# Light-head products and weighted parts of the attention phase moved from GpSimd to VectorE

A Trainium2 kernel in raw Bass, reviewed for correctness before it was run.

## The reference

~~~python
import numpy as np
import jax
import jax.numpy as jnp
def _softmax(x, axis=-1):
    return jax.nn.softmax(x, axis=axis)
def _gelu(x):
    return jax.nn.gelu(x, approximate=True)
def _silu(x):
    return jax.nn.silu(x)
def _sigmoid(x):
    return jax.nn.sigmoid(x)
def _layernorm(x, axis=-1, eps=1e-05):
    m = jnp.mean(x, axis=axis, keepdims=True)
    v = jnp.var(x, axis=axis, keepdims=True)
    return (x - m) / jnp.sqrt(v + eps)
def _scatter_add(tgt, idx, src, axis=0):
    return tgt.at[idx].add(src)
def _segment_sum(src, seg, n):
    return jax.ops.segment_sum(src, seg, n)
kernel_name = 'mk_macaron_d1_jaxref_r8_d56d55'
def setup_inputs(seed: int=0):
    np.random.seed(seed)
    _w = jnp.asarray
    def _L0_attn_setup():
        import jax, jax.numpy as jnp
        import numpy as np
        import math
        N_EMBD = 128
        N_HEAD = 16
        BLOCK_SIZE = 128
        B, T = (4, 128)
        key = jax.random.key(seed)
        ks = jax.random.split(key, 7)
        C = N_EMBD
        return {'x': jax.random.normal(ks[0], (B, T, C), dtype=jnp.float32), 'Wqk': jax.random.normal(ks[1], (C, 2 * C), dtype=jnp.float32) * 0.02, 'bqk': jnp.zeros((2 * C,), dtype=jnp.float32), 'Wgate': jax.random.normal(ks[2], (C, N_HEAD), dtype=jnp.float32) * 0.02, 'bgate': jnp.zeros((N_HEAD,), dtype=jnp.float32), 'Wproj': jax.random.normal(ks[3], (C, C), dtype=jnp.float32) * 0.02, 'bproj': jnp.zeros((C,), dtype=jnp.float32)}
    _L0_attn_in = _L0_attn_setup()
    def _L0_ffn_setup():
        import jax, jax.numpy as jnp
        import numpy as np
        B, T, D, E = (4, 128, 128, 8)
        HD = 4 * D
        key = jax.random.key(seed)
        k1, k2, k3, k4 = jax.random.split(key, 4)
        std = 0.5 * D ** (-0.5)
        bound = 3.0 ** 0.5 * std
        x = jax.random.normal(k1, (B, T, D), dtype=jnp.float32)
        router_w = jax.random.normal(k2, (E, D), dtype=jnp.float32) * 0.02
        expert_fc = jax.random.uniform(k3, (E, D, HD), dtype=jnp.float32, minval=-bound, maxval=bound)
        expert_proj = jax.random.normal(k4, (E, D, HD), dtype=jnp.float32) * 0.02
        return {'x': x, 'router_w': router_w, 'expert_fc': expert_fc, 'expert_proj': expert_proj}
    _L0_ffn_in = _L0_ffn_setup()
    _d = {'L0_attn_x': _L0_attn_in['x'], 'L0_attn_Wqk': _L0_attn_in['Wqk'], 'L0_attn_bqk': _L0_attn_in['bqk'], 'L0_attn_Wgate': _L0_attn_in['Wgate'], 'L0_attn_bgate': _L0_attn_in['bgate'], 'L0_attn_Wproj': _L0_attn_in['Wproj'], 'L0_attn_bproj': _L0_attn_in['bproj'], 'L0_ffn_router_w': _L0_ffn_in['router_w'], 'L0_ffn_expert_fc': _L0_ffn_in['expert_fc'], 'L0_ffn_expert_proj': _L0_ffn_in['expert_proj']}
    _x0 = _d['L0_attn_x']
    _d['L0_attn_x'] = jax.random.normal(jax.random.fold_in(jax.random.key(seed), 1), (8, 512, 128), dtype=_x0.dtype)
    del _x0
    return _d
def reference(L0_attn_x, L0_attn_Wqk, L0_attn_bqk, L0_attn_Wgate, L0_attn_bgate, L0_attn_Wproj, L0_attn_bproj, L0_ffn_router_w, L0_ffn_expert_fc, L0_ffn_expert_proj):
    def _L0_attn_ref(x, Wqk, bqk, Wgate, bgate, Wproj, bproj):
        import jax, jax.numpy as jnp
        import numpy as np
        import math
        N_EMBD = 128
        N_HEAD = 16
        BLOCK_SIZE = 128
        B, T = (4, 128)
        Bx, Tx, C = x.shape
        H = N_HEAD
        D = C // H
        windows = jnp.array([max(4, BLOCK_SIZE // 2 ** h) for h in range(H)], dtype=jnp.int32)
        qk = x @ Wqk + bqk
        q, k = jnp.split(qk, 2, axis=-1)
        v = k
        q = q.reshape(Bx, Tx, H, D).transpose(0, 2, 1, 3)
        k = k.reshape(Bx, Tx, H, D).transpose(0, 2, 1, 3)
        v = v.reshape(Bx, Tx, H, D).transpose(0, 2, 1, 3)
        i = jnp.arange(Tx)[:, None]
        j = jnp.arange(Tx)[None, :]
        mask = (j <= i)[None] & (j > i - windows[:, None, None])
        att = jnp.einsum('bhtd,bhsd->bhts', q, k) * (1.0 / math.sqrt(D))
        att = jnp.where(mask[None], att, -jnp.inf)
        att = jax.nn.softmax(att, axis=-1)
        out = jnp.einsum('bhts,bhsd->bhtd', att, v)
        combined = out.transpose(0, 2, 1, 3)
        gates = jax.nn.softmax(x @ Wgate + bgate, axis=-1)
        gated = (combined * gates[..., None]).reshape(Bx, Tx, C)
        return gated @ Wproj + bproj
    def _L0_ffn_ref(x, router_w, expert_fc, expert_proj):
        import jax, jax.numpy as jnp
        import numpy as np
        B, T, D, E = (4, 128, 128, 8)
        HD = 4 * D
        logits = jnp.einsum('btd,ed->bte', x, router_w)
        probs = jax.nn.softmax(logits, axis=-1)
        expert_ids = jnp.argmax(probs, axis=-1)
        mask = jax.nn.one_hot(expert_ids, E, dtype=x.dtype)
        h = jnp.einsum('btd,edh->ebth', x, expert_fc)
        h = jnp.square(jax.nn.relu(h))
        out_e = jnp.einsum('ebth,edh->ebtd', h, expert_proj)
        output = jnp.einsum('ebtd,bte->btd', out_e, mask)
        return output
    x = L0_attn_x
    x = x + 0.5 * _L0_ffn_ref(_layernorm(x, axis=-1), L0_ffn_router_w, L0_ffn_expert_fc, L0_ffn_expert_proj)
    x = x + _L0_attn_ref(_layernorm(x, axis=-1), L0_attn_Wqk, L0_attn_bqk, L0_attn_Wgate, L0_attn_bgate, L0_attn_Wproj, L0_attn_bproj)
    x = x + 0.5 * _L0_ffn_ref(_layernorm(x, axis=-1), L0_ffn_router_w, L0_ffn_expert_fc, L0_ffn_expert_proj)
    return x
_drawn_inputs = setup_inputs
def setup_inputs(seed=0):
    import zlib
    import numpy as np
    out = dict(_drawn_inputs(seed))
    spreads = {'L0_attn_bqk': (0.0, 0.8), 'L0_attn_bgate': (0.0, 0.8), 'L0_attn_bproj': (0.0, 0.1)}
    factors = {'L0_attn_Wqk': 8.0, 'L0_attn_Wgate': 8.0, 'L0_attn_Wproj': 8.0}
    for name, (base, spread) in spreads.items():
        noise = np.random.default_rng([zlib.crc32(name.encode()), seed]).standard_normal(out[name].shape)
        drawn = base * np.exp(spread * noise) if base else spread * noise
        out[name] = jnp.asarray(drawn.astype(out[name].dtype))
    for name, factor in factors.items():
        out[name] = (out[name] * factor).astype(out[name].dtype)
    return out
~~~

## The kernel before

This version passed the check below.

Parts that the change does not touch are left out, as marked.

~~~python
import concourse.bass as bass
from concourse import mybir
from contextlib import ExitStack
B, T, C = 8, 512, 128
N_TILES = B * T // 128
N_HEADS, HEAD = 16, 8
WINDOWS = [max(4, 128 // 2 ** h) for h in range(N_HEADS)]
DENSE = 4
LIGHT = N_HEADS - DENSE
LC = LIGHT * HEAD
SHIFTS = 4
E, HID = 8, 512
KT = HID // 128
SEG = ((slice(0, 12), slice(12, N_TILES)), (slice(0, 20), slice(20, N_TILES)))
SEG_TILES = [[s.stop - s.start for s in segs] for segs in SEG]
MOST = max(max(n) for n in SEG_TILES)
NBS = [[n + E - 1 for n in ns] for ns in SEG_TILES]
BLOCK0 = [(0, n[0]) for n in NBS]
NB = sum(NBS[0])
SCALE = HEAD ** -0.5
EPS = 1e-5
BIG = 1e30
NP = NB // 2
CROSS = [n[0] // 2 for n in NBS]
LQ, DK, LK, GL = 0, LC, LC + DENSE * HEAD, LC + C
QKG = LC + C + N_HEADS
UNITS = 7
RG = 2
GROUPS = N_TILES // RG
LN1 = (slice(0, 6), slice(6, 12), slice(12, 22), slice(22, N_TILES))
LN2 = (slice(0, 12), slice(12, 20), slice(20, N_TILES))
LN_TILES = max(s.stop - s.start for s in (*LN1, *LN2))
OUT_BANK = (2, 6)
ROW = 2 * C + 1
NO_TOKEN = 2.0
PAD = 8
PREV = [min(w, 128) for w in WINDOWS[:DENSE]]
SCORE_AT = []
for h in range(DENSE):
    SCORE_AT.append((h // 2, 0 if h % 2 == 0 else 128 + PREV[h - 1]))
BANK_COLS = [sum(128 + PREV[h] for h in (0, 1)), sum(128 + PREV[h] for h in (2, 3))]
SLOTS = DENSE + 2
SIDE = [sum(PREV[1:h]) for h in range(DENSE)]
CONST = {"ident": 128, "below": 128, "first_of_ties": E, "block_no": max(max(n) for n in NBS), "full_blocks": MOST,
# ... lines 45 to 49 left out
CONST_COLS = _at
SOON = CONST_AT["mask_first"][0]
def macaron(nc, x_in, w_qkg, b_qkg, w_q4, w_k4, b_q4, b_k4, w_proj, b_proj, w_router, w_fc, w_out, consts, out):
    f32, bf16, i32, u32 = mybir.dt.float32, mybir.dt.bfloat16, mybir.dt.int32, mybir.dt.uint32
    ALU, ACT, AX = mybir.AluOpType, mybir.ActivationFunctionType, mybir.AxisListType
    ds = bass.ds
    ctx = ExitStack()
    with ctx:
        def sb(name, shape, dt=f32):
            return ctx.enter_context(nc.sbuf_tensor(name, shape, dt))
        def sem(name):
            return ctx.enter_context(nc.semaphore(name))
        bank = [ctx.enter_context(nc.psum_tensor(f"bank{i}", [128, 512], f32)) for i in range(8)]
# ... lines 63 to 66 left out
        P = late[:, N_TILES * C:].rearrange("p (u s k) -> p u s k", u=2, k=128)
# ... lines 68 to 139 left out
        PT = sb("PT", [128, 2, SLOTS, 128])
# ... lines 141 to 152 left out
        rows_d = nc.dram_tensor("rows_d", [NB * 128, C], f32, kind="Internal")
        late_rows_d = nc.dram_tensor("late_rows_d", [NB * 128, ROW], f32, kind="Internal")
        y_d = nc.dram_tensor("y_d", [NB * 128, C], f32, kind="Internal")
        k_d = nc.dram_tensor("k_d", [PAD + B * T, LC], f32, kind="Internal")
# ... lines 157 to 228 left out
        FILL = 8
        EARLY_OUT = 6
        LATE = ((0, 8), (8, NBS[1][0]), (NBS[1][0], NB))
# ... lines 232 to 253 left out
        def normalise_batch(eng, i):
# ... lines 255 to 261 left out
            eng.tensor_tensor(xb[:, :, :], xn[:, ds(i * 4, 4), :],
                              rstd[:, ds(i * 4, 4)].unsqueeze(2).to_broadcast([128, 4, C]), ALU.mult).then_inc(xb_s, 1)
        def light_products(eng, i, u):
            lq = qkg[:, u, :, LQ:LQ + LC]
            eng.wait_ge(ks_s[u], (i // 2 + 1) * 32 * SHIFTS)
# ... lines 267 to 270 left out
            eng.tensor_tensor(prod[:, :, :, :], ks[:, u, :, :, :],
                              lq.unsqueeze(1).to_broadcast([128, SHIFTS, 4, LC]), ALU.mult).then_inc(lprod_s, 1)
        def light_parts(eng, i, u):
            eng.wait_ge(lp_s, i + 1)
            eng.tensor_tensor(part4[:, :, :, :].rearrange("p s t d -> p (s t) d"),
# ... lines 276 to 311 left out
                if f:
                    a, b = LATE[k]
                    sp.dma_start(xid[:, a:b, :], late_rows_d[a * 128:b * 128, C:].rearrange("(n p) c -> p n c", p=128)
                                 ).then_inc(xid_s[k], 16)
            def store(f, j, v):
                if f:
                    return
                sp.wait_ge(y_s, 2 * j + v + 1)
                sp.dma_start(y_d[ds(j * 256 + v * 128, 128), :], ys[:, v, :]).then_inc(st_s[v], 16)
            def ffn(f):
                def step(j, first=False, last=False):
                    if not first:
                        store(f, j - 1, 1)
                    if not last:
                        sp.wait_ge(px_s, j + (NP * f + 2))
                        load(f, j + 2)
                    store(f, j, 0)
                sp.wait_ge(scat_s[0], 16 * placed(f, 0))
                load(f, 0)
                load_late(f, 0)
                sp.wait_ge(px_s, NP * f + 1)
                load(f, 1)
                load_late(f, 1)
                step(0, first=True)
                with sp.Fori(1, CROSS[f] - 2) as j:
                    step(j)
                sp.wait_ge(scat_s[1], 16 * placed(f, 1))
                load_late(f, 2)
                with sp.Fori(CROSS[f] - 2, NP - 2) as j:
                    step(j)
                step(NP - 2, last=True)
                step(NP - 1, last=True)
                store(f, NP - 1, 1)
            def keys(i, u):
                sp.wait_ge(qkg_s, 2 * i + 2)
                sp.dma_start(k_d[ds(i * T + PAD, T), :].rearrange("(t p) c -> p t c", p=128),
                             qkg[:, u, :, LK:LK + LC]).then_inc(kw_s, 16)
                sp.wait_ge(kw_s, i * 16 + 16)
                for s in range(SHIFTS):
                    sp.dma_start(ks[:, u, s, :, :],
                                 k_d[ds(i * T + (PAD + s + 1 - SHIFTS), T), :].rearrange("(t p) c -> p t c", p=128)
                                 ).then_inc(ks_s[u], 16)
                for s in range(SHIFTS):
                    sp.dma_start(ks4[:, u, s, :, :],
                                 k_d[ds(i * T + (PAD + s + 1 - 2 * SHIFTS), T), 0:HEAD].rearrange(
                                     "(t p) c -> p t c", p=128)).then_inc(ks_s[u], 16)
                for h in range(1, DENSE):
                    sp.dma_start(v_side[SIDE[h]:SIDE[h] + PREV[h], u, :, (h - 1) * HEAD:h * HEAD],
                                 qkg[128 - PREV[h]:128, u, 0:3, DK + h * HEAD:DK + (h + 1) * HEAD]
                                 ).then_inc(v_side_s[u], 16)
            ffn(0)
            sp.wait_ge(zero_s, 48)
            sp.wait_ge(no_row_s, 1)
            for i in range(B):
                keys(i, i % 2)
                a, b = i * FILL, min((i + 1) * FILL, NB)
                if a < b:
                    sp.dma_start(late_rows_d[a * 128:b * 128, :].rearrange("(p n) c -> p n c", p=128),
                                 no_token.unsqueeze(1).to_broadcast([128, b - a, ROW])).then_inc(no_token_s, 16)
            ffn(1)
            sp.wait_ge(out_s, 16 * NB)
        @block.gpsimd
        def _(pool):
            pool.memset(yg[:, 0:NP, :], 0.0).then_inc(cleared_s, 1)
            pool.memset(ones[:, :], 1.0).then_inc(cleared_s, 1)
            pool.memset(minus_half[:, :], -0.5).then_inc(cleared_s, 1)
            pool.memset(P[:, :, :, :], 0.0).then_inc(cleared_s, 1)
            pool.memset(v_side[:, :, :, :], 0.0).then_inc(cleared_s, 1)
            pool.memset(den_side[:, :, :, :], 0.0).then_inc(cleared_s, 1)
            pool.memset(sc[:, :, :, :], -BIG).then_inc(cleared_s, 1)
            def scatter(f, h, tiles, steps):
                pool.wait_ge(norm_s, steps)
                pool.wait_ge(slot_s, 2 * f + h + 1)
                for t in range(tiles.start, tiles.stop):
                    pool.indirect_dma_start(
                        out=(late_rows_d if f else rows_d)[:, :],
                        out_offset=bass.IndirectOffsetOnAxis(ap=slot[:, t:t + 1].bitcast(u32), axis=0),
                        in_=rows[:, t, :] if f else xn[:, t, :], in_offset=None).then_inc(scat_s[h], 16)
            def put_out(blocks):
                for b in blocks:
                    pool.wait_ge(y_s, 2 * NP + b + 1)
                    pool.indirect_dma_start(
                        out=out_rows, out_offset=bass.IndirectOffsetOnAxis(ap=xid[:, b, C:C + 1].bitcast(u32), axis=0),
                        in_=xid[:, b, 0:C], in_offset=None, bounds_check=B * T - 1, oob_is_err=False).then_inc(out_s, 16)
            def gather(h):
                for v in range(2):
                    pool.wait_ge(st_s[v], 16 * (CROSS[0] + 1 if h == 0 else NP))
                for t in range(SEG[0][h].start, SEG[0][h].stop):
                    pool.indirect_dma_start(
                        out=yg[:, t, :], out_offset=None, in_=y_d[0:(BLOCK0[0][h] + NBS[0][h]) * 128, :],
                        in_offset=bass.IndirectOffsetOnAxis(ap=slot[:, t:t + 1].bitcast(u32), axis=0)
                    ).then_inc(gath_s[t // 4], 16)
            def squares(n, tiles):
                pool.wait_ge(cent_s, n + 1)
                pool.wait_ge(var_s, n)
                pool.tensor_tensor(sq[:, 0:len_of(tiles), :], xn[:, tiles, :], xn[:, tiles, :], ALU.mult).then_inc(sq_s, 1)
            def centre(tiles):
                pool.wait_ge(mean_s, 1)
                pool.tensor_tensor(xn[:, tiles, :], x[:, tiles, :],
                                   rowsum[:, tiles].unsqueeze(2).to_broadcast([128, len_of(tiles), C]), ALU.add
                                   ).then_inc(cent_s, 1)
            def add_output_bias(n, tiles):
                pool.wait_ge(att_w_s, 16 * 8)
                pool.wait_ge(cent_s, n + 1)
                pool.tensor_tensor(x[:, tiles, :], x[:, tiles, :],
                                   bproj[:, :].unsqueeze(1).to_broadcast([128, len_of(tiles), C]), ALU.add).then_inc(bias_s, 1)
            def roots(k, tiles):
                pool.wait_ge(eps_s, k)
                pool.tensor_tensor(rstd[:, tiles], var[:, tiles], minus_half[:, 0:len_of(tiles)], ALU.pow).then_inc(root_s, 1)
            def window(i):
                if i > 0:
                    light_products(pool, i, i % 2)
                if i in (1, 3):
                    roots(i // 2 + 1, LN2[i // 2 + 1])
                if i + 2 < B:
                    normalise_batch(pool, i + 2)
                if i == 1:
                    centre(LN2[2])
                    squares(6, LN2[2])
                if 3 <= i < 7:
                    roots(i, batch(i - 3))
                    normalise(pool, 1, (root_s, i), batch(i - 3))
                if i == 2:
                    add_output_bias(6, slice(LN2[1].start, N_TILES))
                if i + 1 < B:
                    light_parts(pool, i, i % 2)
            pool.wait_ge(zero_s, 48)
            scatter(0, 0, SEG[0][0], 1)
            scatter(0, 1, SEG[0][1], 2)
            gather(0)
            squares(4, LN2[0])
            normalise_batch(pool, 0)
            gather(1)
            add_output_bias(4, LN2[0])
            for i in range(B):
                window(i)
            pool.wait_ge(no_token_s, 16 * -(-NB // FILL))
            scatter(1, 0, slice(0, 16), 6)
            scatter(1, 0, batch(4), 7)
            put_out(range(0, EARLY_OUT))
            normalise(pool, 1, (rstd_s, len(SEG[0]) + 3), SEG[1][1])
            scatter(1, 1, SEG[1][1], 8)
            put_out(range(EARLY_OUT, NB))
        @block.scalar
        def _(act):
            act.preload_act_table(ACT.Exp)
            def squares(n, tiles, at=0):
                act.wait_ge(cent_s, n + 1)
                if at == 0 and n:
                    act.wait_ge(var_s, n)
                act.activation(sq[:, at:at + len_of(tiles), :], xn[:, tiles, :], ACT.Square).then_inc(sq_s, 1)
            def square_sums(n, tiles):
                act.wait_ge(cent_s, n + 1)
                act.wait_ge(var_s, n)
                for t in range(tiles.start, tiles.stop):
                    ins = act.activation(sq[:, t - tiles.start, :], xn[:, t, :], ACT.Square, accum_out=var[:, t:t + 1])
                ins.then_inc(var_s, 1)
            def route_copy(f, g, banks):
                m = GROUPS * f + g
                act.wait_ge(rt_px_s, m + 1)
                if m >= 2:
                    act.wait_ge(logit_s, m - 1)
                act.activation(rT[:, m % 2, :], bank[banks[g % 2]][:, 0:RG * 128], ACT.Copy).then_inc(rt_T_s, 1)
            def copy_rows(f, j, v):
                if v == 0:
                    act.wait_ge(px_s, j + (NP * f + 1))
                act.activation(xT[:, v, :], bank[5][:, v * 128:(v + 1) * 128], ACT.Copy).then_inc(xT_s, 1)
            its_expert = [act.alloc_register(f"expert_of_block{v}") for v in range(2)]
            def load_expert(j, v):
                act.reg_load(its_expert[v], expert[0:1, ds(2 * j + v, 1)])
            def copy_weights(v):
                e = act.snap(its_expert[v], min_val=0, max_val=E - 1)
                act.activation(fcb[:, v, :], fc[:, ds(e, 1), :].rearrange("p e h -> p (e h)"), ACT.Copy)
            def squares_of(f, j, v):
                act.wait_ge(r_s, 2 * j + (2 * NP * f + v + 1))
                block_h = hT[:, v, :, :].rearrange("p k c -> p (k c)")
                act.activation(block_h, block_h, ACT.Square).then_inc(hT_s, 1)
            def ffn_step(f, j, left=2):
                if left == 0:
                    squares_of(f, j, 0)
                    squares_of(f, j, 1)
                    return
                act.wait_ge(h_s, 2 * j + (2 * NP * f + 1))
                copy_weights(0)
                squares_of(f, j, 0)
                load_expert(j + 1, 1)
                copy_rows(f, j + 1, 0)
                act.wait_ge(h_s, 2 * j + (2 * NP * f + 2))
                copy_weights(1)
                copy_rows(f, j + 1, 1)
                if left > 1:
                    load_expert(j + 2, 0)
                squares_of(f, j, 1)
            def ffn(f, work, before=()):
                for v in range(2):
                    load_expert(0, v)
                    if f and v:
                        act.wait_ge(proj_s, B)
                    copy_weights(v)
                load_expert(1, 0)
                for w in before:
                    w()
                for v in range(2):
                    copy_rows(f, 0, v)
                for lo, hi in runs(0, NP - 2, work):
                    for w in work.get(lo, ()):
                        w()
                    if hi > lo + 1:
                        with act.Fori(lo, hi) as j:
                            ffn_step(f, j)
                    else:
                        ffn_step(f, lo)
                ffn_step(f, NP - 2, left=1)
                ffn_step(f, NP - 1, left=0)
            def copy_batch(i):
                act.wait_ge(a_px_s, i + 1)
                act.activation(xnT[:, i % 2, :], bank[6][:, :], ACT.Copy).then_inc(a_xT_s, 1)
            def copy_queries(i, heads):
                act.wait_ge(q_s, i + 1)
                for h in heads:
                    act.activation(qT[:, i % 2, h, :], bank[7][:, :], ACT.Identity, bias=bq4s[:, h:h + 1],
                                   scale=const("head_scale")[:, h:h + 1]).then_inc(qkT_s, 1)
            def copy_keys(i):
                act.wait_ge(k_s, i + 1)
                act.activation(kT[:, i % 2, :], bank[6][:, :], ACT.Identity, bias=bk4[:, 0:1]).then_inc(qkT_s, 1)
            def dense_probs(i, n):
                act.wait_ge(nmax_s, UNITS * i + n + 1)
                if n == 1 and i:
                    act.wait_ge(pt_s, UNITS * i)
                t, heads = unit(n)
                rows = P[:, t % 2, :, :].rearrange("p s k -> p (s k)")
                for h, a0, w in heads:
                    s, to = bank[(n + i) % 2], 128 * (h + 1)
                    if 0 < h and 128 < w:
                        side = 128 * (SLOTS - 1) + SIDE[h]
                        act.activation(rows[:, side:side + w - 128], s[:, a0:a0 + w - 128], ACT.Exp,
# ... lines 548 to 605 left out
            act.wait_ge(ffn_w_s, 32)
            ffn(0, {CROSS[0] - 2: [lambda: act.wait_ge(slot_s, 2)]})
            act.wait_ge(att_w_s, 16 * 8)
            act.activation(bq4s[:, :], bq4[:, :], ACT.Copy, scale=SCALE).then_inc(bq_s, 1)
# ... lines 610 to 621 left out
            act.wait_ge(slot_s, 3)
            ffn(1, {0: [lambda: square_sums(13, batch(B - 2))], 1: [lambda: square_sums(14, batch(B - 1))],
                    CROSS[1] - 2: [lambda: act.wait_ge(slot_s, 4)]},
                before=[lambda: route_copy(1, 14, (2, 4)), lambda: route_copy(1, 15, (2, 4))])
        @block.vector
        def _(dve):
# ... lines 628 to 725 left out
                dve.wait_ge(py_s, 2 * j + (2 * NP * f + v + 1))
                made = bank[OUT_BANK[f] + v][:, 0:128]
                if f:
                    rest = xid[:, ds(2 * j + v, 1), 0:C]
                    nc.vector.scalar_tensor_tensor(rest, made.unsqueeze(1), 0.5, rest, ALU.mult, ALU.add).then_inc(y_s, 1)
                    return
                if not fresh:
                    dve.wait_ge(st_s[v], j * 16)
                nc.vector.tensor_copy(ys[:, v, :], made).then_inc(y_s, 1)
            def ffn_step(f, j, first=False, second=False, between=()):
                relu(f, j, 0)
                if not first:
                    copy_out(f, j - 1, 1, fresh=second and f == 0)
                for w in between:
                    w()
                relu(f, j, 1)
                copy_out(f, j, 0, fresh=first and f == 0)
            def ffn(f, work):
                for lo, hi in runs(0, NP, {0, 1, *work}):
                    if hi > lo + 1:
                        with dve.Fori(lo, hi) as j:
                            ffn_step(f, j)
                    else:
                        between, after = work.get(lo, ((), ()))
                        ffn_step(f, lo, lo == 0, lo == 1, between)
                        for w in after:
                            w()
                copy_out(f, NP - 1, 1)
            def residual(tiles, n):
                for g in range(tiles.start // 4, tiles.stop // 4):
                    dve.wait_ge(gath_s[g], 64)
                nc.vector.scalar_tensor_tensor(x[:, tiles, :], yg[:, tiles, :], 0.5, x[:, tiles, :],
                                               ALU.mult, ALU.add).then_inc(xres_s, 1)
                dve.wait_ge(xres_s, n)
            def add_bias(i, k):
                dve.wait_ge(qkg_p_s, 2 * i + k + 1)
                nc.vector.tensor_tensor(qkg[:, i % 2, 2 * k:2 * k + 2, :],
                                        bank[5][:, 0:2 * QKG].rearrange("p (t c) -> p t c", t=2),
                                        bqkg[:, :].unsqueeze(1).to_broadcast([128, 2, QKG]), ALU.add).then_inc(qkg_s, 1)
            def dense_max(i, n):
                dve.wait_ge(s_s, UNITS * i + n + 1)
                t, heads = unit(n)
                s = bank[(n + i) % 2]
                if n == 0:
                    mx = nc.vector.tensor_reduce(nmax[:, 0, :], s[:, :].rearrange("p (h k) -> p h k", h=DENSE),
                                                 AX.X, ALU.max, negate=True)
                else:
                    for h, a0, w in heads:
                        mx = nc.vector.tensor_reduce(nmax[:, t, h:h + 1], s[:, a0:a0 + w], AX.X, ALU.max, negate=True)
                mx.then_inc(nmax_s, 1)
            def light_sums(i):
                dve.wait_ge(lprod_s, i + 1)
                nc.vector.tensor_reduce(sc[:, 0:SHIFTS, :, 0].rearrange("p s t -> p (s t)"),
                                        prod4[:, :, :, :].rearrange("p s t d -> p (s t) d"), AX.X, ALU.add)
                step(nc.vector.tensor_reduce(sc[:, SHIFTS:, :, :].rearrange("p s t h -> p (s t) h"),
                                             prod[:, :, :, :].rearrange("p s t (h d) -> p (s t) h d", d=HEAD),
                                             AX.X, ALU.add))
                step(nc.vector.tensor_tensor(sc[:, :, 0, :], sc[:, :, 0, :],
                                             const("light_mask").rearrange("p (s h) -> p s h", s=8), ALU.add))
            def light_scores(i):
                scm_s = scm[:, :].rearrange("p (s a) -> p s a", s=8)
                sc_s = sc[:, :, :, :].rearrange("p s t h -> p s (t h)")
                step(nc.vector.tensor_reduce(lmax[:, :], sc_s.rearrange("p s a -> p a s"), AX.X, ALU.max))
                nc.vector.tensor_tensor(scm_s, sc_s, lmax[:, :].unsqueeze(1).to_broadcast([128, 8, 4 * LIGHT]),
                                        ALU.subtract).then_inc(lsc_s, 1)
            def gate_logits(i):
                g = qkg[:, i % 2, :, GL:]
                dve.wait_ge(qkg_s, 2 * i + 2)
                if i:
                    dve.wait_ge(ge_s, i)
                step(nc.vector.tensor_reduce(gmax[:, :], g, AX.X, ALU.max))
                nc.vector.tensor_tensor(gl[:, :, :], g, gmax[:, :].unsqueeze(2).to_broadcast([128, 4, N_HEADS]),
                                        ALU.subtract).then_inc(gl_s, 1)
            def over_d(a):
                return a.unsqueeze(a.ndim).to_broadcast(list(a.shape) + [HEAD])
            def light_outputs(i):
                dve.wait_ge(lpart_s, i + 1)
                nc.vector.tensor_reduce(o4[:, :], part4[:, :, :, :].rearrange("p s t d -> p (t d) s"), AX.X, ALU.add)
                nc.vector.tensor_reduce(den[:, i % 2, :, DENSE:], pl4.rearrange("p s t h -> p t h s"), AX.X, ALU.add)
                step(nc.vector.tensor_reduce(osh[:, :, :].rearrange("p t c -> p (t c)"),
                                             part[:, :, :, :].rearrange("p s t c -> p (t c) s"), AX.X, ALU.add))
                step(nc.vector.tensor_tensor(osh[:, :, 0:HEAD], osh[:, :, 0:HEAD],
                                             o4[:, :].rearrange("p (t d) -> p t d", d=HEAD), ALU.add))
            def gate(i):
                u = i % 2
                dve.wait_ge(ge_s, i + 1)
                step(nc.vector.tensor_reduce(gsum[:, :], ge[:, u, :, :], AX.X, ALU.add))
                dve.wait_ge(p_s, probs_after(i, UNITS - 1))
                step(nc.vector.tensor_tensor(den[:, u, :, 0:DENSE], den[:, u, :, 0:DENSE], den_side[:, u, :, :], ALU.add))
                step(nc.vector.tensor_tensor(dg[:, :, :], den[:, u, :, :],
                                             gsum[:, :].unsqueeze(2).to_broadcast([128, 4, N_HEADS]), ALU.mult))
                step(nc.vector.reciprocal(rc[:, :, :], dg[:, :, :]))
                step(nc.vector.tensor_tensor(fac[:, :, :], ge[:, u, :, :], rc[:, :, :], ALU.mult))
                if i:
                    dve.wait_ge(gp_s, i)
                nc.vector.tensor_tensor(gated[:, :, DENSE * HEAD:].rearrange("p t (h d) -> p t h d", d=HEAD),
                                        osh[:, :, :].rearrange("p t (h d) -> p t h d", d=HEAD),
                                        over_d(fac[:, :, DENSE:]), ALU.mult)
                dve.wait_ge(pv_s, 4 * i + 4)
                nc.vector.tensor_tensor(gated[:, :, 0:DENSE * HEAD].rearrange("p t (h d) -> p t h d", d=HEAD),
                                        bank[4][:, 0:4 * DENSE * HEAD].rearrange("p (t h d) -> p t h d", t=4, d=HEAD),
                                        over_d(fac[:, :, 0:DENSE]), ALU.mult).then_inc(gated_s, 1)
            def attended(i):
                dve.wait_ge(proj_s, i + 1)
                dve.wait_ge(bias_s, 1 if i < LN2[0].stop // 4 else 2)
                nc.vector.tensor_tensor(x[:, ds(i * 4, 4), :], bank[7][:, :].rearrange("p (t c) -> p t c", t=4),
                                        x[:, ds(i * 4, 4), :], ALU.add).then_inc(att_s, 1)
            def half_attended(i):
                dve.wait_ge(att_s, i)
            besides = {
                (0, 2): lambda: light_products(nc.vector, 0, 0),
                (0, 0): lambda: residual(LN2[1], 4), (0, 1): lambda: row_sums(LN2[1]), (0, 3): lambda: centre(LN2[1]),
                (0, 5): lambda: variance(5, LN2[1]), (0, 6): lambda: scaled_variance(5, LN2[1]),
                (1, 1): lambda: residual(LN2[2], 5), (1, 2): lambda: (row_sums(LN2[2]), means(LN2[2])),
                (2, 1): lambda: variance(6, LN2[2]), (2, 4): lambda: scaled_variance(6, LN2[2]),
                (6, 4): lambda: choose(1, 0, 2),
                (6, 6): lambda: (count_blocks(1, 0, 2), place_blocks(1, 0)),
                (7, 1): lambda: place_tokens(1, 0, 2),
                (B - 1, 5): lambda: (light_parts(nc.vector, B - 1, (B - 1) % 2), light_outputs(B - 1)),
            }
            def slot_of(i, n):
                nxt = ahead(i, n, 2)
                if nxt:
                    dense_max(*nxt)
                if i >= 2 and n == (0 if i + 1 < B else 4):
                    half_attended(i - 1)
                    row_sums(batch(i - 2))
                    if i == 2:
                        dve.wait_ge(cent_s, len(LN1) + len(LN2))
                    centre(batch(i - 2))
                if i:
                    if n == 0:
                        light_outputs(i - 1)
                    if n == 1:
                        gate(i - 1)
                    if n == 6:
                        attended(i - 1)
                early = i + 1 == B
                if n == 3 - early:
                    light_sums(i)
                if i + 1 < B:
                    if n in (2, 4):
                        add_bias(i + 1, n // 2 - 1)
                    if n == 5:
                        gate_logits(i + 1)
                if n == 4 - early:
                    light_scores(i)
                if i >= 2:
                    if n == (4 if i == 2 else 2) and i + 1 < B:
                        variance(7 + i - 2, batch(i - 2))
                    if n == (6 if i == 2 else 5) and i < 6:
                        scaled_variance(7 + i - 2, batch(i - 2))
                if (i, n) in besides:
                    besides[i, n]()
            dve.wait_ge(const_s, 16)
            dve.wait_ge(cleared_s, 7)
            dve.wait_ge(x_in_s[0], 16)
            row_sums(LN1[0])
            centre(LN1[0])
            dve.wait_ge(x_in_s[1], 16)
            row_sums(LN1[1])
            centre(LN1[1])
            dve.wait_ge(x_in_s[2], 16)
            row_sums(LN1[2])
            centre(LN1[2])
            sum_squares(0, LN1[0], 0)
            sum_squares(1, LN1[1], LN1[0].stop)
            spread(1, SEG[0][0])
            choose(0, 0, 4)
            dve.wait_ge(x_in_s[3], 16)
            row_sums(LN1[3])
            centre(LN1[3])
            normalise(nc.vector, 0, (rstd_s, 1), SEG[0][0])
            count_blocks(0, 0, 4)
            place_blocks(0, 0)
            place_tokens(0, 0, 4)
            variance(2, LN1[2])
            variance(3, LN1[3])
            spread(3, SEG[0][1])
            choose(0, 1, 3)
            normalise(nc.vector, 0, (rstd_s, 2), SEG[0][1])
            count_blocks(0, 1, 3)
            place_blocks(0, 1)
            place_tokens(0, 1, 3)
            def add_early(i):
                return lambda: residual(batch(i), i + 1)
            def sum_early(i):
                return lambda: row_sums(batch(i))
            def centre_early(i):
                return lambda: centre(batch(i), more=i < 2)
            def squares_early(i):
                return lambda: sum_squares(4, batch(i), 4 * i, more=i < 2)
            def root_early(last=False):
                return lambda: root_step(LN2[0], last)
            ffn(0, {NP - 8: ([add_early(0)], [add_early(1)]),
                    NP - 7: ([add_early(2)], [sum_early(0)]),
                    NP - 6: ([sum_early(1)], [sum_early(2)]),
                    NP - 5: ([centre_early(0)], [centre_early(1)]),
                    NP - 4: ([centre_early(2)], ()),
                    NP - 3: ((), [squares_early(0)]),
                    NP - 2: ([squares_early(1)], [squares_early(2)]),
                    NP - 1: ([lambda: root_guess(4, LN2[0]), root_early()], [root_early(), root_early(last=True)])})
            nc.vector.memset(no_token, NO_TOKEN).then_inc(no_row_s, 1)
            nc.vector.tensor_copy(token.bitcast(i32), const("token"))
            dve.wait_ge(att_w_s, 16 * 8)
            dve.wait_ge(late_const_s, 16)
            add_bias(0, 0)
            normalise_batch(nc.vector, 1)
            add_bias(0, 1)
            gate_logits(0)
            dense_max(0, 0)
            dense_max(0, 1)
            for i in range(B):
                for n in range(UNITS):
                    slot_of(i, n)
            last = SEG[1][1]
            spread(11, batch(4))
            normalise(nc.vector, 1, (rstd_s, len(SEG[0]) + 2), batch(4))
            gate(B - 1)
            half_attended(B - 1)
            row_sums(batch(B - 2))
            centre(batch(B - 2))
            attended(B - 1)
            half_attended(B)
            row_sums(batch(B - 1))
            centre(batch(B - 1))
            def late_loaded(k):
                return lambda: dve.wait_ge(xid_s[k], 16)
            def root_late(last_step=False):
                return lambda: root_step(last, last_step)
            choose(1, 1, 2)
            ffn(1, {0: ([late_loaded(0)], ()),
                    1: ((), [lambda: root_guess(14, last), root_late()]),
                    2: ([root_late()], [root_late(True)]),
                    3: ([lambda: count_blocks(1, 1, 2)], [lambda: place_blocks(1, 1)]),
                    LATE[1][0] // 2: ([late_loaded(1), lambda: place_tokens(1, 1, 2)], ()),
                    CROSS[1]: ([late_loaded(2)], ())})
        @block.tensor
        def _(pe):
            def route_turn(f, g, banks):
                m = GROUPS * f + g
                if f == 0:
                    pe.wait_ge(cent_s, 1 + [RG * g < tiles.stop for tiles in LN1].index(True))
                else:
                    pe.wait_ge(cent_s, len(LN1) + len(LN2) + 1 + RG * g // 4)
                if f == 1 and RG * g == SEG[1][1].start:
                    pe.wait_ge(slot_s, 3)
                if m > 1:
                    pe.wait_ge(rt_T_s, m - (banks[0] != banks[1]))
                for k in range(RG):
# ... lines 976 to 1081 left out
            def outputs(i, t):
# ... lines 1083 to 1087 left out
                u = i % 2
                v = lambda tile, h: qkg[:, u, tile, DK + h * HEAD:DK + (h + 1) * HEAD]
                o = lambda h, to: bank[4][:, (t * DENSE + h) * HEAD:(t * DENSE + to) * HEAD]
                if t:
                    pe.matmul(o(0, 1), PT[:, t % 2, 0, :], v(t - 1, 0), start=True, stop=False)
# ... lines 1093 to 1182 left out
            last_added()
            ffn(1, {1: [lambda: rank(1, 1, 2)]})
def kernel(**inputs):
    import numpy as np
# ... lines 1187 to 1200 left out
    consts = {
# ... lines 1202 to 1205 left out
        "first_of_ties": np.tile(np.arange(E, 0, -1), (128, 1)),
        "block_no": np.tile(np.arange(max(max(n) for n in NBS)), (128, 1)),
        "full_blocks": np.tile(128 * np.arange(MOST), (128, 1)),
# ... lines 1209 to 1228 left out
    args = [nc.dram_tensor(f"in_{n}", v.shape, mb.dt.from_np(v.dtype), kind="ExternalInput").ap() for n, v in arrays.items()]
    out = nc.dram_tensor("out_rows", (B, T, C), mb.dt.float32, kind="ExternalOutput").ap()
# ... lines 1231 to 1234 left out
~~~

## The change

The light heads form query-key products (`light_products`) and probability-weighted values (`light_parts`) elementwise. GpSimd did nearly all of this work, inside `window(i)`. The change places both on VectorE directly before their consumers, `light_sums(i)` and `light_outputs(i - 1)`. GpSimd keeps the normalisation, root, bias and scatter work, and the handoff between the two engines for every light batch goes away.

~~~diff
--- before.py
+++ after.py
@@ -418,10 +418,8 @@
             def roots(k, tiles):
                 pool.wait_ge(eps_s, k)
                 pool.tensor_tensor(rstd[:, tiles], var[:, tiles], minus_half[:, 0:len_of(tiles)], ALU.pow).then_inc(root_s, 1)
             def window(i):
-                if i > 0:
-                    light_products(pool, i, i % 2)
                 if i in (1, 3):
                     roots(i // 2 + 1, LN2[i // 2 + 1])
                 if i + 2 < B:
                     normalise_batch(pool, i + 2)
@@ -432,10 +430,8 @@
                     roots(i, batch(i - 3))
                     normalise(pool, 1, (root_s, i), batch(i - 3))
                 if i == 2:
                     add_output_bias(6, slice(LN2[1].start, N_TILES))
-                if i + 1 < B:
-                    light_parts(pool, i, i % 2)
             pool.wait_ge(zero_s, 48)
             scatter(0, 0, SEG[0][0], 1)
             scatter(0, 1, SEG[0][1], 2)
             gather(0)
@@ -832,9 +828,8 @@
                                         x[:, ds(i * 4, 4), :], ALU.add).then_inc(att_s, 1)
             def half_attended(i):
                 dve.wait_ge(att_s, i)
             besides = {
-                (0, 2): lambda: light_products(nc.vector, 0, 0),
                 (0, 0): lambda: residual(LN2[1], 4), (0, 1): lambda: row_sums(LN2[1]), (0, 3): lambda: centre(LN2[1]),
                 (0, 5): lambda: variance(5, LN2[1]), (0, 6): lambda: scaled_variance(5, LN2[1]),
                 (1, 1): lambda: residual(LN2[2], 5), (1, 2): lambda: (row_sums(LN2[2]), means(LN2[2])),
                 (2, 1): lambda: variance(6, LN2[2]), (2, 4): lambda: scaled_variance(6, LN2[2]),
@@ -854,15 +849,17 @@
                         dve.wait_ge(cent_s, len(LN1) + len(LN2))
                     centre(batch(i - 2))
                 if i:
                     if n == 0:
+                        light_parts(nc.vector, i - 1, (i - 1) % 2)
                         light_outputs(i - 1)
                     if n == 1:
                         gate(i - 1)
                     if n == 6:
                         attended(i - 1)
                 early = i + 1 == B
                 if n == 3 - early:
+                    light_products(nc.vector, i, i % 2)
                     light_sums(i)
                 if i + 1 < B:
                     if n in (2, 4):
                         add_bias(i + 1, n // 2 - 1)
~~~

## The check

The check is the build for the chip, then a run in the instruction-level simulator with its race detector on. The run must end, and the outputs must be finite and agree with the reference within bounds. The ways it can end:

A. it passes
B. a data race: two accesses to the same memory (SBUF, PSUM or DRAM) that nothing orders, a PSUM bank conflict among them
C. a semaphore race: a wait that different increments can meet, or an increment or clear that is not ordered with a wait and can change what the wait sees
D. deadlock or hang: instructions wait on each other for ever, whether the build finds the cycle, the simulator stops, or the run times out
E. NaN or inf turns up in an output or on the way
F. wrong values: finite, but they differ from the reference by more than the check allows
G. a read of memory that was never written or still holds another tile's data, or an access out of bounds
H. the build refuses the kernel: no space, an operand or instruction that the hardware rules do not allow, or a check of the builder such as low-precision accumulation
I. the chip stops the program with an error

## The review, before the run

**Counts.** `light_products` now runs on VectorE for i = 0..7: at n = 3, or n = 2 for the last batch. `light_parts` runs for 0..6 at slot (i+1, 0), and for 7 through the kept `besides` entry. `lprod_s` and `lpart_s` each still reach 8, so nothing is doubled or missing.

**Deadlock.** `light_outputs(i - 1)` already waited for `lpart_s`, hence for `lp_s`, at the same point. `light_sums(i)` already waited for `lprod_s`, hence for `ks_s`. VectorE therefore waits for nothing new, and GpSimd waits for less.

**Same-engine hazards.** `light_sums` waits for `lprod_s` and `light_outputs` for `lpart_s`, which covers read-after-write. The last readers of `prod` and `part` are wrapped in `step`, so the next overwrite is safe. Both functions already ran on VectorE once (i = 0 and i = 7), so operand shapes are accepted.

**`ks`, `ks4`, `qkg`.** `keys(i)` waits for `qkg_s >= 2i+2`, raised by VectorE at (i-1, 4). That is after `light_parts(i-2)` at (i-1, 0) and its `lpart_s` wait. Each `ks_s[u]` batch is 8 DMAs × 16 = 128, equal to `32 * SHIFTS`.

**Data GpSimd shares with others.**
- `x` is guarded by `bias_s`, and `sq` by `var_s`/`sq_s`.
- `rowsum` and `cent_s` are guarded by `dve.wait_ge(cent_s, len(LN1) + len(LN2))`.
- `xb` and earlier `rstd` use are ordered through `xb_s` and TensorE.
- The in-place `normalise` must follow TensorE's routing reads of `xn`. That wait is not shown and is presumably explicit.

**What the removed handoff also ordered.** `scatter` waits for totals of `norm_s`, which several engines raise:
- VectorE raises 1 and 2 in the first feed-forward.
- GpSimd raises 3 to 6 in windows 3 to 6, through `normalise(pool, 1, (root_s, i), batch(i - 3))`.
- VectorE raises the seventh after the slots, through `normalise(nc.vector, 1, ..., batch(4))`.
- GpSimd raises the eighth, after its wait for 7.

`scatter(1, 0, slice(0, 16), 6)` needs `norm_s >= 6` to mean that GpSimd's four normalisations are done.

Before the change, `light_parts(pool, 6, 0)` followed `normalise` for batch 3 in window 6. Its `lpart_s` increment held VectorE at slot (7, 0). VectorE's seventh increment was therefore always after GpSimd's sixth.

Now no visible VectorE wait depends on GpSimd's last two normalisations. The last GpSimd result TensorE needs is `normalise_batch(pool, 7)` in window 5, which precedes the `normalise` of batch 2 there. `bias_s` was raised by window 2. `rstd_s` on this path belongs to VectorE, whose other late waits are on TensorE, ScalarE, DMA or itself.

Increments 5 and 6 are thus unordered with VectorE's. The wait for 6 can be met by 2 + 3 + 1, with batch 3 still being written. GpSimd's program order does not help: the Trainium skill's GPSIMD Engine Reference says completion gates only what waits on the instruction's semaphore, not the next Pool instruction.

In simulated time GpSimd is probably far ahead, so the values would come out right. A detector working from order rather than timing should still report it. The author ordered exactly this kind of mixed counter for `cent_s` with the explicit wait at i = 2, and `norm_s` has no counterpart in view.

**Numerics.** The same elementwise multiplications run on either engine, and no uninitialised read is added.

**Least trust:** `pool.wait_ge(norm_s, steps)` with steps = 6, against VectorE's increment for batch 4. The hidden body of `normalise` could hold a wait that closes it, but its callers pass it no such count.

A 27%, B 6%, C 60%, D 2%, E 1%, F 2%, G 1%, H 1%, I 0%.

Forecast: C.

## The result

The version failed with a semaphore race.

~~~text
SemaphoreRace: DVE (I-3121) increments semaphore 126:rows_normalised from 6 to 7 and is not ordered after Pool (I-621)'s wait for it >= 6, which can be met by Pool (I-618) (incremented it to 6) and also by this update: on hardware the wait may pass after either.
~~~

## The repair

A later version passed the same check. Against the failing version:

~~~diff
--- before.py
+++ after.py
@@ -931,18 +931,19 @@
             add_bias(0, 1)
             gate_logits(0)
             dense_max(0, 0)
             dense_max(0, 1)
             for i in range(B):
                 for n in range(UNITS):
                     slot_of(i, n)
             last = SEG[1][1]
             spread(11, batch(4))
+            dve.wait_ge(norm_s, 6)
             normalise(nc.vector, 1, (rstd_s, len(SEG[0]) + 2), batch(4))
             gate(B - 1)
             half_attended(B - 1)
             row_sums(batch(B - 2))
             centre(batch(B - 2))
             attended(B - 1)
             half_attended(B)
             row_sums(batch(B - 1))
             centre(batch(B - 1))
~~~

## Why

**The counter.** `norm_s` is one semaphore raised by two engines, and `scatter` waits for its total: `pool.wait_ge(norm_s, steps)`. The tool calls it `rows_normalised`. The declaration and the body of `normalise` are left out, but the visible calls give the numbers.

- VectorE makes increments 1 and 2, with its two `normalise(nc.vector, 0, ...)` calls.
- GpSimd makes 3 to 6, with `normalise(pool, 1, (root_s, i), batch(i - 3))` for i = 3, 4, 5, 6.
- VectorE makes 7, with `normalise(nc.vector, 1, (rstd_s, len(SEG[0]) + 2), batch(4))`.
- GpSimd makes 8, after `scatter(1, 0, batch(4), 7)` has waited for 7.

So the update "from 6 to 7" is VectorE's batch 4. The Pool update to 6 is the one in `window(6)`. The wait for 6 belongs to `scatter(1, 0, slice(0, 16), 6)`.

**What ordered them before.** Two handoffs did it, and both were deleted.

- In `window(6)`, `light_parts(pool, i, i % 2)` came after the normalisation of batch 3. It raised the light-parts count to 7, and VectorE's `light_outputs(i - 1)` at slot (7, 0) waits for that with `dve.wait_ge(lpart_s, i + 1)`.
- In `window(7)`, `light_products(pool, i, i % 2)` raised `lprod_s` to 8. VectorE's `light_sums(7)` waits for that with `dve.wait_ge(lprod_s, i + 1)`.

Either one put VectorE's seventh increment after GpSimd's sixth. Neither wait was written for that purpose.

**What the change does.** VectorE now raises `lprod_s` and `lpart_s` itself, so its waits on them say nothing about GpSimd. `window(6)` ends with the normalisation and `window(7)` does nothing. VectorE can in principle reach batch 4 while GpSimd has made only increments 3 to 5. Then 2 + 3 + 1 = 6 meets the wait for 6 although batch 3 is unfinished. In the simulated run the sixth increment did come first; the tool objects because nothing forces that.

**The repair.** The one added line is `dve.wait_ge(norm_s, 6)`, directly before VectorE's batch-4 call. Only increments 1 to 6 can meet that wait: the seventh follows it on VectorE, and the eighth follows GpSimd's wait for 7. The value 6 therefore again means that the first six normalisations are done. This is a real order between the engines, so it cures the race rather than silencing the check.

It closes no visible cycle. GpSimd's normalisation for i = 6 waits on `roots(6, ...)`. VectorE's fourth batch call of `scaled_variance`, apparently its source, is at slot (5, 5), earlier in VectorE's code than the new wait. The passing run agrees.

The repair changes nothing else. The moved products stay on VectorE, so moving them was not itself the fault.

**Not settled.** The left-out bodies of `normalise`, `spread` and `scaled_variance` cannot be checked. Nor does any run show whether restoring just one of the two old handoffs would have been enough; not run.

## On a chip

The run shows no harm: if VectorE's increment landed before GpSimd's sixth, the wait would pass with batch 3's normalisation unfinished. The Trainium skill's GPSIMD Engine Reference says that consecutive Pool instructions are no barrier between the Q7 cores; whether GpSimd's own program order would protect the indirect DMA's read of batch 3's `rows` is not shown. This rests on the code and that page; how likely such timing is on a chip is not shown.

## The review in hindsight

The review forecast C and named the wait and the increment that the message reports, with the sum (2 + 3 + 1) by which that increment could meet the wait. The deciding step was to ask what else the deleted handoff had ordered, then to list who raises `norm_s` in which turn and look for any remaining VectorE wait on GpSimd's last normalisations.

One point is incomplete. It credits the old order to `light_parts(pool, 6, 0)` and slot (7, 0) alone. The deleted `light_products(pool, i, i % 2)` in `window(7)` also followed the sixth normalisation, and `light_sums(7)` waited for it on VectorE. The conclusion stands, since the change removed both links.

It was right to mark the left-out body of `normalise` as a place that could still close the gap, and to expect GpSimd to be ahead in simulated time: the tool reports an update from 6 to 7. The output values of that run are not shown.

## What to carry to other kernels

When work moves from one engine to another, the handoff semaphores between them stop ordering everything that stood before them in the old engine's program. List what else relied on those waits, not only the data of the moved work. For every semaphore raised by more than one engine, check that each waited-for total can be reached by one set of increments only; if a later increment could stand in for an earlier one, make the later engine wait for the earlier count before it increments, and check that this new wait can itself be met by the intended increments alone and closes no cycle.
